# Semaphore rework in a hand-synchronised RNN plus mixture-of-experts kernel: output-store gating and the ordering of the constant tiles ahead of the first statistics matmul

A Trainium2 kernel in raw Bass, reviewed for correctness before it was run.

## The reference

~~~python
import numpy as np
import jax
import jax.numpy as jnp
def _softmax(x, axis=-1):
    return jax.nn.softmax(x, axis=axis)
def _gelu(x):
    return jax.nn.gelu(x, approximate=True)
def _silu(x):
    return jax.nn.silu(x)
def _sigmoid(x):
    return jax.nn.sigmoid(x)
def _layernorm(x, axis=-1, eps=1e-05):
    m = jnp.mean(x, axis=axis, keepdims=True)
    v = jnp.var(x, axis=axis, keepdims=True)
    return (x - m) / jnp.sqrt(v + eps)
def _scatter_add(tgt, idx, src, axis=0):
    return tgt.at[idx].add(src)
def _segment_sum(src, seg, n):
    return jax.ops.segment_sum(src, seg, n)
kernel_name = 'mk_adaln_ffn_d1_seqx_r8_c1958a'
def setup_inputs(seed: int=0):
    np.random.seed(seed)
    _w = jnp.asarray
    def _rec_inputs():
        import jax
        import jax.numpy as jnp
        _rk = jax.random.key(seed)
        x = -0.000125 + 0.9999 * jax.random.normal(jax.random.fold_in(_rk, 1), (32, 32, 128), jnp.float32)
        _lenS = 32 - jax.random.randint(jax.random.fold_in(_rk, 7), (32,), 0, max(1, 32 // 4) + 1, jnp.int32)
        _lenS2 = 32 - jax.random.randint(jax.random.fold_in(_rk, 8), (32,), 0, max(1, 32 // 4) + 1, jnp.int32)
        cond_1024 = -0.00493535 + 1.00056 * jax.random.normal(jax.random.fold_in(_rk, 11), (32, 128), jnp.float32)
        return (x, cond_1024)
    x, cond_1024 = _rec_inputs()
    def _L0_cond_setup():
        import jax, jax.numpy as jnp
        import numpy as np
        N, T, D, H = (64, 64, 128, 128)
        key = jax.random.key(seed)
        k1, k2, k3, k4 = jax.random.split(key, 4)
        x = jax.random.normal(k1, (N, T, D), dtype=jnp.float32)
        h0 = jax.random.normal(k2, (N, H), dtype=jnp.float32)
        Wx = jax.random.normal(k3, (D, H), dtype=jnp.float32) / jnp.sqrt(jnp.float32(D))
        Wh = jax.random.normal(k4, (H, H), dtype=jnp.float32) / jnp.sqrt(jnp.float32(H))
        b = jnp.zeros((H,), dtype=jnp.float32)
        return {'x': x, 'h0': h0, 'Wx': Wx, 'Wh': Wh, 'b': b}
    _L0_cond_all = _L0_cond_setup()
    _L0_cond_in = {k: v for k, v in _L0_cond_all.items() if k in ('Wx', 'Wh', 'b')}
    del _L0_cond_all
    def _L0_ffn_setup():
        import jax, jax.numpy as jnp
        import numpy as np
        H = 128
        I = 128
        E = 16
        K = 4
        LIMIT = 7.0
        ALPHA = 1.702
        EPS = 1e-05
        key = jax.random.key(seed)
        ks = jax.random.split(key, 8)
        x = jax.random.normal(ks[0], (2, 64, H), dtype=jnp.float32)
        norm_scale = jnp.ones((H,), dtype=jnp.float32)
        wg = jax.random.normal(ks[1], (H, E), dtype=jnp.float32) * 0.02
        bg = jax.random.normal(ks[2], (E,), dtype=jnp.float32) * 0.02
        w1 = jax.random.normal(ks[3], (E, H, 2 * I), dtype=jnp.float32) * 0.02
        b1 = jax.random.normal(ks[4], (E, 2 * I), dtype=jnp.float32) * 0.02
        w2 = jax.random.normal(ks[5], (E, I, H), dtype=jnp.float32) * 0.02
        b2 = jax.random.normal(ks[6], (E, H), dtype=jnp.float32) * 0.02
        return {'x': x, 'norm_scale': norm_scale, 'wg': wg, 'bg': bg, 'w1': w1, 'b1': b1, 'w2': w2, 'b2': b2}
    _L0_ffn_all = _L0_ffn_setup()
    _L0_ffn_in = {k: v for k, v in _L0_ffn_all.items() if k in ('norm_scale', 'wg', 'bg', 'w1', 'b1', 'w2', 'b2')}
    del _L0_ffn_all
    return {'x': x, 'cond_1024': cond_1024, 'L0_cond_Wx': _L0_cond_in['Wx'], 'L0_cond_Wh': _L0_cond_in['Wh'], 'L0_cond_b': _L0_cond_in['b'], 'L0_ffn_norm_scale': _L0_ffn_in['norm_scale'], 'L0_ffn_wg': _L0_ffn_in['wg'], 'L0_ffn_bg': _L0_ffn_in['bg'], 'L0_ffn_w1': _L0_ffn_in['w1'], 'L0_ffn_b1': _L0_ffn_in['b1'], 'L0_ffn_w2': _L0_ffn_in['w2'], 'L0_ffn_b2': _L0_ffn_in['b2']}
def reference(x, cond_1024, L0_cond_Wx, L0_cond_Wh, L0_cond_b, L0_ffn_norm_scale, L0_ffn_wg, L0_ffn_bg, L0_ffn_w1, L0_ffn_b1, L0_ffn_w2, L0_ffn_b2):
    import jax
    import jax.numpy as jnp
    def _L0_cond_ref(x, h0, Wx, Wh, b):
        import jax, jax.numpy as jnp
        import numpy as np
        N, T, D, H = (64, 64, 128, 128)
        xw = jnp.einsum('ntd,dh->nth', x, Wx) + b
        def step(prev_h, xw_t):
            next_h = jnp.tanh(xw_t + prev_h @ Wh)
            return (next_h, next_h)
        _, hs = jax.lax.scan(step, h0, jnp.swapaxes(xw, 0, 1))
        return jnp.swapaxes(hs, 0, 1)
    def _L0_ffn_ref(x, norm_scale, wg, bg, w1, b1, w2, b2):
        import jax, jax.numpy as jnp
        import numpy as np
        H = 128
        I = 128
        E = 16
        K = 4
        LIMIT = 7.0
        ALPHA = 1.702
        EPS = 1e-05
        shape = x.shape
        xf = x.reshape(-1, shape[-1])
        xn = xf * jax.lax.rsqrt(jnp.mean(xf * xf, axis=-1, keepdims=True) + EPS) * norm_scale
        logits = xn @ wg + bg
        vals, idx = jax.lax.top_k(logits, K)
        gates = jax.nn.softmax(vals, axis=-1)
        gate_full = jnp.einsum('tke,tk->te', jax.nn.one_hot(idx, E, dtype=gates.dtype), gates)
        h = jnp.einsum('th,ehd->etd', xn, w1) + b1[:, None, :]
        a = jnp.minimum(h[..., ::2], LIMIT)
        b = jnp.clip(h[..., 1::2], -LIMIT, LIMIT)
        s = a * jax.nn.sigmoid(ALPHA * a) * (b + 1.0)
        y = jnp.einsum('eti,eih->eth', s, w2) + b2[:, None, :]
        t = jnp.einsum('eth,te->th', y, gate_full)
        return x + t.reshape(shape)
    x = x + _L0_ffn_ref(_L0_cond_ref(x, cond_1024, L0_cond_Wx, L0_cond_Wh, L0_cond_b), L0_ffn_norm_scale, L0_ffn_wg, L0_ffn_bg, L0_ffn_w1, L0_ffn_b1, L0_ffn_w2, L0_ffn_b2)
    return x
_drawn_inputs = setup_inputs
def setup_inputs(seed=0):
    import zlib
    import numpy as np
    out = dict(_drawn_inputs(seed))
    spreads = {'L0_cond_b': (0.0, 0.1), 'L0_ffn_norm_scale': (1.0, 0.6)}
    factors = {'L0_ffn_wg': 4.586,
     'L0_ffn_bg': 8.0,
     'L0_ffn_w1': 4.882,
     'L0_ffn_b1': 8.0,
     'L0_ffn_w2': 4.819,
     'L0_ffn_b2': 6.78}
    for name, (base, spread) in spreads.items():
        noise = np.random.default_rng([zlib.crc32(name.encode()), seed]).standard_normal(out[name].shape)
        drawn = base * np.exp(spread * noise) if base else spread * noise
        out[name] = jnp.asarray(drawn.astype(out[name].dtype))
    for name, factor in factors.items():
        out[name] = (out[name] * factor).astype(out[name].dtype)
    return out
~~~

## The kernel before

This version failed with a data race:

~~~text
RaceCondition: Single-core race (core 0)
READ(ones) without proper synchronization with prior op WRITE(ones) which is Pool instruction #9, but this READ is only synchronized with Pool instructions through #7.
Prior Instruction I-94 :  PL Memset out=[dt.float32@ones_set:[[1, 128], [1, 1]]] mode=Const constant=1065353216 
Current Instruction I-1344 :  PE Matmult wait:S[m_read]>=2 out=[dt.float32@psM_set:[[512, 128], [1, 1]]] in=[dt.float32@ones_set:[[1, 128], [1, 1]], dt.float32@sq_set:[[1024, 128], [1, 128]]] start_tensor_calc=True stop_tensor_calc=True tile_size=(128, 128) tile_position=(0, 0) 
~~~

~~~python
import concourse.bass as bass
from concourse import mybir
from contextlib import ExitStack
def adaln_rnn_moe_kernel(nc, x, cond, wx, wh, b, norm_scale, wg, bg, w1, b1, w2, b2, out):
    F32 = mybir.dt.float32
    F32R = mybir.dt.float32r
    U32 = mybir.dt.uint32
    ALU = mybir.AluOpType
    ACT = mybir.ActivationFunctionType
    AX = mybir.AxisListType
    N, T, D = x.shape
    E, H, I2 = w1.shape
    P = 128
    W = 512
    K = 4
    LIMIT, EPS = 7.0, 1e-05
    TL = P // N
    NT = N * T // P
    NG = 4
    EG = E // NG
    HI, LO, HI2 = 0, 32, 64
    GR = HI2 + E
    CHUNKS = [1, 1, 2, 4]
    NC = len(CHUNKS)
    TILE0 = [sum(CHUNKS[:c]) for c in range(NC + 1)]
    EXPERTS = [W // (n * P) for n in CHUNKS]
    UNIT0 = [sum(E // r for r in EXPERTS[:c]) for c in range(NC + 1)]
    NU = UNIT0[NC]
    LAG = 3
    SUM_DEPTH = 5
    HEAD = TL
    STEP_SLOTS = 3
    STATS = [None, 2, 5, 11]
    RSTD = [None, 3, 6, 12]
    GATES = [0, 4, 7, 13]
    GATES_T = [0, 4, 8, 15]
    ROWS_OUT = [8, 13, 20, None]
    ctx = ExitStack()
    with ctx:
        def sb(name, shape, dt=F32):
            return ctx.enter_context(nc.sbuf_tensor(name, shape, dt))
        def pb(name):
            return ctx.enter_context(nc.psum_tensor(name, [P, W], F32))
        def sem(name):
            return ctx.enter_context(nc.semaphore(name))
        rows = sb("rows", [N + 2, D])
        wx_sb = sb("wx_sb", [D, H])
        wh_sb = sb("wh_sb", [H, H])
        x_sb = sb("x_sb", [P, NT, D])
        b1_sb = sb("b1_sb", [LO + E, I2])
        wg_sb = sb("wg_sb", [H, E])
        bg_sb = sb("bg_sb", [P, E])
        b2_sb = sb("b2_sb", [HI2 + E, H])
        w1_sb = sb("w1_sb", [H, E, I2])
        w2_sb = sb("w2_sb", [P, E, H])
        ident = sb("ident", [P, P])
        zeros = sb("zeros", [P, P])
        ones = sb("ones", [P, 1])
        neg_half = sb("neg_half", [P, 1])
        euler = sb("euler", [P, NT * K])
        limit_col = sb("limit_col", [P, 1])
        iota_e = sb("iota_e", [P, E])
        pair_id = sb("pair_id", [P, E])
        select = sb("select", [P, E, P], F32R)
        wg_scaled = sb("wg_scaled", [H, E])
        b_col = sb("b_col", [P, 2])
        lim_b1a = sb("lim_b1a", [P, E])
        one_b1b = sb("one_b1b", [P, E])
        b1_hi = sb("b1_hi", [LO + E, I2], F32R)
        b1_rows = sb("b1_rows", [P, 2, P], F32R)
        b2_hi = sb("b2_hi", [HI2 + E, H], F32R)
        b2_rows = sb("b2_rows", [P, H], F32R)
        w1_hi = sb("w1_hi", [H, E, 2, P], F32R)
        w1_lo = sb("w1_lo", [H, E, 2, P], F32R)
        w2_hi = sb("w2_hi", [P, E, H], F32R)
        w2_lo = sb("w2_lo", [P, E, H], F32R)
        xT = sb("xT", [D, NT * P])
        hT = sb("hT", [H, (T + 1) * N])
        xh = sb("xh", [H, NT * P])
        sq = sb("sq", [H, NT * P])
        xn = sb("xn", [H, NT * P])
        xn_hi = sb("xn_hi", [H, NT * P], F32R)
        xn_lo = sb("xn_lo", [H, NT * P], F32R)
        meansq = sb("meansq", [P, NT])
        rstd = sb("rstd", [P, NT])
        raw = sb("raw", [P, NT, E])
        logits = sb("logits", [P, NT, E])
        top = sb("top", [P, NT, 8])
        top_i = sb("top_i", [P, NT, 8], U32)
        top_f = sb("top_f", [P, NT, K])
        diff = sb("diff", [P, NT, K])
        expo = sb("expo", [P, NT, K])
        den = sb("den", [P, NT])
        inv = sb("inv", [P, NT])
        gate_k = sb("gate_k", [P, NT, K])
        hot = sb("hot", [P, NT, E, K])
        gates = sb("gates", [P, NT, E])
        gate_parts = sb("gate_parts", [P, NT, GR], F32R)
        gT = sb("gT", [P, NT * P], F32R)
        relu_a = sb("relu_a", [P, 2, W])
        swish = sb("swish", [P, 3, W])
        lin0 = sb("lin0", [P, 2, W])
        lin = sb("lin", [P, 2, W])
        act = sb("act", [P, 2, W])
        actg = sb("actg", [P, 3, W])
        act_hi = sb("act_hi", [P, SUM_DEPTH, W], F32R)
        act_lo = sb("act_lo", [P, SUM_DEPTH, W], F32R)
        yT = sb("yT", [P, NT * P])
        y_sb = sb("y_sb", [P, NT, D])
        psA = [pb("psA0"), pb("psA1")]
        psB = [pb("psB0"), pb("psB1")]
        psG, psY, psR, psM = pb("psG"), pb("psY"), pb("psR"), pb("psM")
        rows_loaded = sem("rows_loaded")
        x0_loaded = sem("x0_loaded")
        x_loaded = sem("x_loaded")
        wx_loaded = sem("wx_loaded")
        wh_loaded = sem("wh_loaded")
        b1_loaded = sem("b1_loaded")
        wg_loaded = sem("wg_loaded")
        bg_loaded = sem("bg_loaded")
        b2_loaded = sem("b2_loaded")
        w1_loaded = [sem(f"w1_loaded{g}") for g in range(NG)]
        w2_loaded = [sem(f"w2_loaded{g}") for g in range(NG)]
        ident_ready = sem("ident_ready")
        consts_ready = sem("consts_ready")
        cond_ready = sem("cond_ready")
        x_t = sem("x_t")
        xT_ready = sem("xT_ready")
        wg_ready = sem("wg_ready")
        b1_rows_ready = sem("b1_rows_ready")
        b2_rows_ready = sem("b2_rows_ready")
        b1_cols_ready = sem("b1_cols_ready")
        select_ready = sem("select_ready")
        w1_ready = sem("w1_ready")
        w2_hi_ready = sem("w2_hi_ready")
        w2_ready = sem("w2_ready")
        m_mm = sem("m_mm")
        m_read = sem("m_read")
        step_mm = sem("step_mm")
        step_done = sem("step_done")
        sq_ready = sem("sq_ready")
        xh_ready = sem("xh_ready")
        rstd_ready = sem("rstd_ready")
        xn_ready = sem("xn_ready")
        diff_ready = sem("diff_ready")
        expo_ready = sem("expo_ready")
        parts_ready = sem("parts_ready")
        gT_ready = sem("gT_ready")
        a_mm = sem("a_mm")
        b_mm = sem("b_mm")
        g_mm = sem("g_mm")
        y_mm = sem("y_mm")
        relu_done = sem("relu_done")
        swish_done = sem("swish_done")
        lin0_done = sem("lin0_done")
        lin_done = sem("lin_done")
        act_done = sem("act_done")
        actg_done = sem("actg_done")
        hi_done = sem("hi_done")
        lo_done = sem("lo_done")
        yT_ready = sem("yT_ready")
        y_ready = sem("y_ready")
        stored = sem("stored")
        dve_chain = sem("dve_chain")
        pool_chain = sem("pool_chain")
        block = ctx.enter_context(nc.Block())
        x_v = x.rearrange("n (j s) d -> s n j d", s=TL)
        out_v = out.rearrange("n (j s) d -> s n j d", s=TL)
        w1_v = w1.rearrange("e h i -> h e i")
        w2_v = w2.rearrange("e i h -> i e h")
        def cols(c):
            return slice(TILE0[c] * P, TILE0[c + 1] * P)
        def hcols(c):
            return slice(N + TILE0[c] * P, N + TILE0[c + 1] * P)
        def tiles(c):
            return slice(TILE0[c], TILE0[c + 1])
        def unit(u):
            c = max(k for k in range(NC) if UNIT0[k] <= u)
            return c, (u - UNIT0[c]) * EXPERTS[c], EXPERTS[c]
        def steps_at(u, slot):
            t = HEAD + STEP_SLOTS * u + slot
            return [t] if u < NU and t < T else []
        def step_psum(t):
            return psR[:, (t % TL) * N:(t % TL + 1) * N]
        def chunk_at(table, v):
            return [c for c in range(NC) if table[c] is not None and table[c] == v]
        def psM_turn(what):
            order = ["rows", "b1", ("stats", 0), ("rstd", 0), ("gates", 0)]
            later = []
            for c in range(NC):
                if c:
                    later += [(STATS[c], 1, ("stats", c)), (RSTD[c], 2, ("rstd", c)), (GATES_T[c], 1, ("gates", c))]
                if ROWS_OUT[c] is not None:
                    later.append((ROWS_OUT[c], 2, ("out", c)))
            later.sort(key=lambda k: k[:2])
            order += [k[2] for k in later] + [("out", NC - 1)]
            return order.index(what) + 1
        @block.sync
        def _(sp):
            sp.dma_start(rows[0:N, :], cond).then_inc(rows_loaded, 16)
            sp.dma_start(wx_sb[:, :], wx).then_inc(wx_loaded, 16)
            sp.dma_start(wh_sb[:, :], wh).then_inc(wh_loaded, 16)
            sp.dma_start(rows[N:N + 1, :], b.rearrange("(a n) -> a n", a=1)).then_inc(rows_loaded, 16)
            sp.dma_start(rows[N + 1:N + 2, :], norm_scale.rearrange("(a n) -> a n", a=1)).then_inc(rows_loaded, 16)
            for g in range(NG):
                ge = slice(g * EG, (g + 1) * EG)
                sp.dma_start(w1_sb[:, ge, :], w1_v[:, ge, :]).then_inc(w1_loaded[g], 16)
                sp.dma_start(w2_sb[:, ge, :], w2_v[:, ge, :]).then_inc(w2_loaded[g], 16)
            for c in range(NC):
                sp.wait_ge(y_ready, c + 1)
                for s in range(TL):
                    sp.dma_start(out_v[s][:, tiles(c), :], y_sb[s * N:(s + 1) * N, tiles(c), :]).then_inc(stored, 16)
            sp.wait_ge(stored, 16 * TL * NC)
        @block.gpsimd
        def _(pool):
            chain = [0]
            def link(ins):
                chain[0] += 1
                ins.then_inc(pool_chain, 1)
                pool.wait_ge(pool_chain, chain[0])
            link(nc.gpsimd.memset(zeros[:, :], 0.0))
            nc.gpsimd.affine_select(out=ident[:, :], in_=zeros[:, :], compare_op=ALU.not_equal, fill=1.0, base=0,
                                    pattern=[[-1, P]], channel_multiplier=1).then_inc(ident_ready, 1)
            pool.dma_start(wg_sb[:, :], wg).then_inc(wg_loaded, 16)
            nc.gpsimd.memset(ones[:, :], 1.0)
            nc.gpsimd.memset(neg_half[:, :], -0.5)
            nc.gpsimd.memset(euler[:, :], 2.718281828459045)
            nc.gpsimd.memset(limit_col[:, :], LIMIT)
            nc.gpsimd.iota(iota_e[:, :], pattern=[[1, E]], base=0, channel_multiplier=0,
                           allow_small_or_imprecise_dtypes=True).then_inc(consts_ready, 1)
            for r in (HI, LO):
                pool.dma_start(b1_sb[r:r + E, :], b1).then_inc(b1_loaded, 16)
            for r in (HI, LO, HI2):
                pool.dma_start(b2_sb[r:r + E, :], b2).then_inc(b2_loaded, 16)
            pool.dma_start(bg_sb[:, :], bg.partition_broadcast(P)).then_inc(bg_loaded, 16)
            def power_rstd(c):
                pool.wait_ge(m_read, psM_turn(("stats", c)))
                nc.gpsimd.tensor_tensor(rstd[:, tiles(c)], meansq[:, tiles(c)],
                                        neg_half[:, :].to_broadcast([P, CHUNKS[c]]), ALU.pow).then_inc(rstd_ready, 1)
            def power_expo(c):
                pool.wait_ge(diff_ready, c + 1)
                nc.gpsimd.tensor_tensor(expo[:, tiles(c), :].rearrange("p j k -> p (j k)"),
                                        euler[:, 0:K * CHUNKS[c]], diff[:, tiles(c), :].rearrange("p j k -> p (j k)"),
                                        ALU.pow).then_inc(expo_ready, 1)
            def split_w2(g):
                ge = slice(g * EG, (g + 1) * EG)
                pool.wait_ge(w2_hi_ready, g + 1)
                nc.gpsimd.tensor_tensor(w2_lo[:, ge, :], w2_sb[:, ge, :], w2_hi[:, ge, :].bitcast(F32),
                                        ALU.subtract).then_inc(w2_ready, 1)
            def add_residuals(c):
                pool.wait_ge(step_done, TL * TILE0[c + 1])
                pool.wait_ge(xT_ready, 3)
                nc.gpsimd.tensor_tensor(xh[:, cols(c)], xT[:, cols(c)], hT[:, hcols(c)], ALU.add).then_inc(xh_ready, 1)
            power_rstd(0)
            split_w2(0)
            power_expo(0)
            for v in range(NU + 3):
                if 1 <= v <= NU:
                    u = v - 1
                    pool.wait_ge(lin0_done, u + 1)
                    if u >= 2:
                        pool.wait_ge(act_done, u - 1)
                    nc.gpsimd.tensor_scalar(lin[:, u % 2, :], lin0[:, u % 2, :], LIMIT + 1.0, 1.0 - LIMIT,
                                            ALU.min, ALU.max).then_inc(lin_done, 1)
                if 2 <= v <= NU + 1:
                    u = v - 2
                    pool.wait_ge(hi_done, u + 1)
                    if u >= SUM_DEPTH:
                        pool.wait_ge(y_mm, u - SUM_DEPTH + 1)
                    nc.gpsimd.tensor_tensor(act_lo[:, u % SUM_DEPTH, :], actg[:, u % 3, :],
                                            act_hi[:, u % SUM_DEPTH, :].bitcast(F32),
                                            ALU.subtract).then_inc(lo_done, 1)
                if 0 <= v <= 2:
                    split_w2(v + 1)
                for c in chunk_at(STATS, v):
                    power_rstd(c)
                for c in chunk_at(RSTD, v):
                    power_expo(c)
                    if c == 1:
                        add_residuals(0)
                    add_residuals(c)
        @block.scalar
        def _(acte):
            for s in range(TL):
                acte.dma_start(x_sb[s * N:(s + 1) * N, 0:1, :], x_v[s][:, 0:1, :]).then_inc(x0_loaded, 16)
            for s in range(TL):
                acte.dma_start(x_sb[s * N:(s + 1) * N, 1:NT, :], x_v[s][:, 1:NT, :]).then_inc(x_loaded, 16)
            acte.wait_ge(ident_ready, 1)
            nc.scalar.activation(act[:, 0, 0:1], zeros[:, 0:1], ACT.Gelu_apprx_sigmoid)
            def tanh(t):
                acte.wait_ge(step_mm, t + 1)
                nc.scalar.activation(hT[:, (t + 1) * N:(t + 2) * N], step_psum(t), ACT.Tanh,
                                     bias=b_col[:, 0:1]).then_inc(step_done, 1)
            def w2_high(g):
                ge = slice(g * EG, (g + 1) * EG)
                acte.wait_ge(w2_loaded[g], 16)
                nc.scalar.activation(w2_hi[:, ge, :], w2_sb[:, ge, :], ACT.Copy).then_inc(w2_hi_ready, 1)
            acte.wait_ge(cond_ready, 1)
            for t in range(HEAD):
                tanh(t)
            acte.wait_ge(consts_ready, 1)
            w2_high(0)
            for u in range(NU):
                c, e0, r = unit(u)
                if u == UNIT0[NC - 1]:
                    acte.wait_ge(b1_cols_ready, 1)
                acte.wait_ge(a_mm, u + 1)
                if u >= 2:
                    acte.wait_ge(swish_done, u - 1)
                nc.scalar.activation(relu_a[:, u % 2, :], psA[u % 2][:, :], ACT.Relu, scale=-1.0,
                                     bias=limit_col[:, :] if r > 1 else lim_b1a[:, e0:e0 + 1]).then_inc(relu_done, 1)
                for t in steps_at(u, 0):
                    tanh(t)
                acte.wait_ge(relu_done, u + 1)
                if u >= 3:
                    acte.wait_ge(act_done, u - 2)
                nc.scalar.activation(swish[:, u % 3, :], relu_a[:, u % 2, :], ACT.Gelu_apprx_sigmoid, scale=-1.0,
                                     bias=limit_col[:, :]).then_inc(swish_done, 1)
                for t in steps_at(u, 1):
                    tanh(t)
                acte.wait_ge(b_mm, u + 1)
                if u >= 2:
                    acte.wait_ge(lin_done, u - 1)
                nc.scalar.activation(lin0[:, u % 2, :], psB[u % 2][:, :], ACT.Identity,
                                     bias=ones[:, :] if r > 1 else one_b1b[:, e0:e0 + 1]).then_inc(lin0_done, 1)
                for t in steps_at(u, 2):
                    tanh(t)
                if u < 3:
                    w2_high(u + 1)
        @block.vector
        def _(dve):
            chain = [0]
            def link(ins):
                chain[0] += 1
                ins.then_inc(dve_chain, 1)
                dve.wait_ge(dve_chain, chain[0])
            def square(c):
                dve.wait_ge(step_done, TL * TILE0[c + 1])
                nc.vector.tensor_tensor(sq[:, cols(c)], hT[:, hcols(c)], hT[:, hcols(c)], ALU.mult).then_inc(sq_ready, 1)
            def stats(c):
                n = CHUNKS[c]
                dve.wait_ge(m_mm, psM_turn(("stats", c)))
                nc.vector.tensor_copy(raw[:, tiles(c), :], psM[:, 16:16 + n * E].rearrange("p (j e) -> p j e", e=E))
                nc.vector.tensor_scalar(meansq[:, tiles(c)], psM[:, 0:n], 1.0 / H, EPS, ALU.mult,
                                        ALU.add).then_inc(m_read, 1)
            def normalise(c):
                dve.wait_ge(m_mm, psM_turn(("rstd", c)))
                m = psM_turn(("rstd", c))
                nc.vector.scalar_tensor_tensor(xn[:, cols(c)], hT[:, hcols(c)], b_col[:, 1:2],
                                               psM[:, 0:CHUNKS[c] * P], ALU.mult, ALU.mult).then_inc(m_read, 1)
                dve.wait_ge(m_read, m)
                link(nc.vector.tensor_copy(xn_hi[:, cols(c)], xn[:, cols(c)]))
                nc.vector.tensor_tensor(xn_lo[:, cols(c)], xn[:, cols(c)], xn_hi[:, cols(c)].bitcast(F32),
                                        ALU.subtract).then_inc(xn_ready, 1)
            def route(c):
                ts = range(TILE0[c], TILE0[c + 1])
                dve.wait_ge(rstd_ready, c + 1)
                for j in ts:
                    last = nc.vector.scalar_tensor_tensor(logits[:, j, :], raw[:, j, :], rstd[:, j:j + 1], bg_sb[:, :],
                                                          ALU.mult, ALU.add)
                link(last)
                for j in ts:
                    last = nc.vector.max(top[:, j, :], logits[:, j, :])
                link(last)
                nc.vector.tensor_tensor(diff[:, tiles(c), :], top[:, tiles(c), 0:K],
                                        top[:, tiles(c), 0:1].to_broadcast([P, CHUNKS[c], K]),
                                        ALU.subtract).then_inc(diff_ready, 1)
                for j in ts:
                    last = nc.vector.max_index(top_i[:, j, :], top[:, j, :], logits[:, j, :])
                link(last)
                link(nc.vector.tensor_copy(top_f[:, tiles(c), :], top_i[:, tiles(c), 0:K]))
                for j in ts:
                    last = nc.vector.tensor_tensor(
                        hot[:, j, :, :], iota_e[:, :].rearrange("p (e o) -> p e o", o=1).to_broadcast([P, E, K]),
                        top_f[:, j:j + 1, :].to_broadcast([P, E, K]), ALU.is_equal)
                link(last)
            def make_gates(c):
                cj = tiles(c)
                dve.wait_ge(expo_ready, c + 1)
                link(nc.vector.tensor_reduce(den[:, cj], expo[:, cj, :], AX.X, ALU.add))
                link(nc.vector.reciprocal(inv[:, cj], den[:, cj]))
                link(nc.vector.tensor_tensor(
                    gate_k[:, cj, :], expo[:, cj, :],
                    inv[:, cj].rearrange("p (j o) -> p j o", o=1).to_broadcast([P, CHUNKS[c], K]), ALU.mult))
                for j in range(TILE0[c], TILE0[c + 1]):
                    last = nc.vector.tensor_tensor(hot[:, j, :, :], hot[:, j, :, :],
                                                   gate_k[:, j:j + 1, :].to_broadcast([P, E, K]), ALU.mult)
                link(last)
                link(nc.vector.tensor_reduce(gates[:, cj, :], hot[:, cj, :, :], AX.X, ALU.add))
                link(nc.vector.tensor_copy(gate_parts[:, cj, HI:HI + E], gates[:, cj, :]))
                nc.vector.tensor_copy(gate_parts[:, cj, HI2:HI2 + E], gates[:, cj, :])
                nc.vector.tensor_tensor(gate_parts[:, cj, LO:LO + E], gates[:, cj, :],
                                        gate_parts[:, cj, HI:HI + E].bitcast(F32),
                                        ALU.subtract).then_inc(parts_ready, 1)
            def copy_gates(c):
                m = psM_turn(("gates", c))
                dve.wait_ge(m_mm, m)
                nc.vector.tensor_copy(gT[0:GR, cols(c)], psM[0:GR, 0:CHUNKS[c] * P]).then_inc(m_read, 1)
            def split_w1(g):
                ge = slice(g * EG, (g + 1) * EG)
                src = w1_sb[:, ge, :].rearrange("h e (i a) -> h e a i", a=2)
                dve.wait_ge(w1_loaded[g], 16)
                for a in range(2):
                    last = nc.vector.tensor_copy(w1_hi[:, ge, a, :], src[:, :, a, :])
                link(last)
                for a in range(2):
                    last = nc.vector.tensor_tensor(w1_lo[:, ge, a, :], src[:, :, a, :],
                                                   w1_hi[:, ge, a, :].bitcast(F32), ALU.subtract)
                last.then_inc(w1_ready, 1)
            def add_h(c):
                dve.wait_ge(y_mm, UNIT0[c + 1])
                dve.wait_ge(xh_ready, c + 1)
                nc.vector.tensor_tensor(yT[:, cols(c)], xh[:, cols(c)], psY[:, 0:CHUNKS[c] * P],
                                        ALU.add).then_inc(yT_ready, 1)
            def copy_rows(c):
                m = psM_turn(("out", c))
                dve.wait_ge(m_mm, m)
                nc.vector.tensor_copy(y_sb[:, tiles(c), :], psM[:, 0:CHUNKS[c] * P]
                                      .rearrange("p (j d) -> p j d", d=D)).then_inc(m_read, 1)
                dve.wait_ge(m_read, m)
                nc.vector.tensor_copy(sq[0:1, 0:1], xn[0:1, 0:1]).then_inc(y_ready, 1)
            nc.vector.memset(b1_rows[:, :, :].bitcast(F32), 0.0)
            nc.vector.memset(b2_rows[:, :].bitcast(F32), 0.0)
            nc.vector.memset(gate_parts[:, :, :].bitcast(F32), 0.0)
            link(nc.vector.memset(gT[:, :].bitcast(F32), 0.0))
            dve.wait_ge(ident_ready, 1)
            link(nc.vector.tensor_tensor(pair_id[:, :], ident[:, HI:HI + E], ident[:, LO:LO + E], ALU.add))
            nc.vector.tensor_copy(select[:, :, :], pair_id[:, :].rearrange("p (e o) -> p e o", o=1)
                                  .to_broadcast([P, E, P])).then_inc(select_ready, 1)
            dve.wait_ge(m_mm, psM_turn("rows"))
            nc.vector.tensor_copy(hT[:, 0:N], psM[:, 0:N])
            nc.vector.tensor_copy(b_col[:, :], psM[:, N:N + 2]).then_inc(m_read, 1)
            dve.wait_ge(m_read, psM_turn("rows"))
            dve.wait_ge(wg_loaded, 16)
            nc.vector.tensor_scalar(wg_scaled[:, :], wg_sb[:, :], b_col[:, 1:2], None, ALU.mult).then_inc(cond_ready, 1)
            dve.wait_ge(x_t, 1)
            nc.vector.tensor_copy(xT[:, 0:P], psB[0][:, 0:P]).then_inc(xT_ready, 1)
            dve.wait_ge(x_t, 2)
            nc.vector.tensor_copy(xT[:, P:4 * P], psB[1][:, 0:3 * P]).then_inc(xT_ready, 1)
            dve.wait_ge(x_t, 3)
            nc.vector.tensor_copy(xT[:, 4 * P:NT * P], psG[:, 0:(NT - 4) * P]).then_inc(xT_ready, 1)
            split_w1(0)
            dve.wait_ge(b1_loaded, 32)
            src = b1_sb[:, :].rearrange("e (i a) -> e a i", a=2)
            link(nc.vector.tensor_copy(b1_hi[0:E, :], b1_sb[0:E, :]))
            link(nc.vector.tensor_copy(b1_hi[LO:LO + E, :], b1_sb[LO:LO + E, :]))
            nc.vector.tensor_copy(b1_rows[0:E, :, :], src[0:E, :, :])
            nc.vector.tensor_tensor(b1_rows[LO:LO + E, :, :], src[LO:LO + E, :, :],
                                    b1_hi[LO:LO + E, :].rearrange("e (i a) -> e a i", a=2).bitcast(F32),
                                    ALU.subtract).then_inc(b1_rows_ready, 1)
            dve.wait_ge(m_mm, psM_turn("b1"))
            nc.vector.tensor_scalar(lim_b1a[:, :], psM[:, 0:E], -1.0, LIMIT, ALU.mult, ALU.add)
            nc.vector.tensor_scalar(one_b1b[:, :], psM[:, E:2 * E], 1.0, None, ALU.add).then_inc(m_read, 1)
            square(0)
            stats(0)
            dve.wait_ge(consts_ready, 1)
            dve.wait_ge(bg_loaded, 16)
            route(0)
            normalise(0)
            split_w1(1)
            make_gates(0)
            dve.wait_ge(b2_loaded, 48)
            for r in (HI, LO, HI2):
                last = nc.vector.tensor_copy(b2_hi[r:r + E, :], b2_sb[r:r + E, :])
            link(last)
            nc.vector.tensor_copy(b2_rows[HI:HI + E, :], b2_sb[HI:HI + E, :])
            nc.vector.tensor_copy(b2_rows[LO:LO + E, :], b2_sb[LO:LO + E, :])
            nc.vector.tensor_tensor(b2_rows[HI2:HI2 + E, :], b2_sb[HI2:HI2 + E, :],
                                    b2_hi[HI2:HI2 + E, :].bitcast(F32), ALU.subtract).then_inc(b2_rows_ready, 1)
            copy_gates(0)
            split_w1(2)
            for v in range(NU + 3):
                for c in range(NC - 1):
                    if v == UNIT0[c + 1] + LAG:
                        add_h(c)
                if 1 <= v <= NU:
                    u = v - 1
                    dve.wait_ge(lin_done, u + 1)
                    dve.wait_ge(swish_done, u + 1)
                    if u >= 2:
                        dve.wait_ge(actg_done, u - 1)
                    nc.vector.tensor_tensor(act[:, u % 2, :], lin[:, u % 2, :], swish[:, u % 3, :],
                                            ALU.mult).then_inc(act_done, 1)
                if 2 <= v <= NU + 1:
                    u = v - 2
                    dve.wait_ge(actg_done, u + 1)
                    if u >= SUM_DEPTH:
                        dve.wait_ge(y_mm, u - SUM_DEPTH + 1)
                    nc.vector.tensor_copy(act_hi[:, u % SUM_DEPTH, :], actg[:, u % 3, :]).then_inc(hi_done, 1)
                if 1 <= v <= NU:
                    u = v - 1
                    dve.wait_ge(g_mm, u + 1)
                    dve.wait_ge(act_done, u + 1)
                    if u >= 3:
                        dve.wait_ge(lo_done, u - 2)
                    nc.vector.tensor_tensor(actg[:, u % 3, :], act[:, u % 2, :], psG[:, :],
                                            ALU.mult).then_inc(actg_done, 1)
                if v == 0:
                    split_w1(3)
                for c in chunk_at(STATS, v + 1):
                    square(c)
                for c in chunk_at(STATS, v):
                    stats(c)
                for c in chunk_at(RSTD, v):
                    route(c)
                    normalise(c)
                for c in chunk_at(GATES, v):
                    if c:
                        make_gates(c)
                for c in chunk_at(GATES_T, v):
                    if c:
                        copy_gates(c)
                for c in chunk_at(ROWS_OUT, v):
                    copy_rows(c)
            add_h(NC - 1)
            copy_rows(NC - 1)
        @block.tensor
        def _(pe):
            def turn(what):
                if psM_turn(what) > 1:
                    pe.wait_ge(m_read, psM_turn(what) - 1)
            def transpose_x(j0, n, bank):
                for j in range(j0, j0 + n):
                    last = nc.tensor.transpose(bank[:, (j - j0) * P:(j - j0 + 1) * P], x_sb[:, j, :], ident[:, :])
                last.then_inc(x_t, 1)
            def step(t):
                if t:
                    pe.wait_ge(step_done, t)
                if t % TL == 0:
                    j = t // TL
                    pe.wait_ge(xT_ready, 1 if j == 0 else 2 if j < 4 else 3)
                    nc.tensor.matmul(psR[:, 0:P], wx_sb[:, :], xT[:, j * P:(j + 1) * P], start=True, stop=True,
                                     skip_group_check=True)
                nc.tensor.matmul(step_psum(t), wh_sb[:, :], hT[:, t * N:(t + 1) * N], start=False, stop=True,
                                 skip_group_check=True).then_inc(step_mm, 1)
            def stats(c):
                pe.wait_ge(sq_ready, c + 1)
                turn(("stats", c))
                for k in range(CHUNKS[c]):
                    j = TILE0[c] + k
                    nc.tensor.matmul(psM[:, k:k + 1], sq[:, j * P:(j + 1) * P], ones[:, :], start=True, stop=True)
                for k in range(CHUNKS[c]):
                    j = TILE0[c] + k
                    last = nc.tensor.matmul(psM[:, 16 + k * E:16 + (k + 1) * E], hT[:, N + j * P:N + (j + 1) * P],
                                            wg_scaled[:, :], start=True, stop=True)
                last.then_inc(m_mm, 1)
            def lay_rstd(c):
                pe.wait_ge(rstd_ready, c + 1)
                turn(("rstd", c))
                for k in range(CHUNKS[c]):
                    last = nc.tensor.transpose(psM[:, k * P:(k + 1) * P],
                                               rstd[:, TILE0[c] + k:TILE0[c] + k + 1].to_broadcast([P, P]), ident[:, :])
                last.then_inc(m_mm, 1)
            def transpose_gates(c):
                pe.wait_ge(parts_ready, c + 1)
                turn(("gates", c))
                for k in range(CHUNKS[c]):
                    last = nc.tensor.transpose(psM[0:GR, k * P:(k + 1) * P],
                                               gate_parts[:, TILE0[c] + k, :].bitcast(F32), ident[:, :])
                last.then_inc(m_mm, 1)
            def up(u, a, bank, done):
                c, e0, r = unit(u)
                n = CHUNKS[c] * P
                if r > 1:
                    rhs = select[:, e0:e0 + r, :]
                    if CHUNKS[c] > 1:
                        rhs = rhs.rearrange("p e (o m) -> p e o m", o=1).to_broadcast([P, r, CHUNKS[c], P])
                    nc.tensor.matmul(bank[:, :], b1_rows[:, a, :], rhs, start=True, stop=False, skip_group_check=True)
                for k in range(r):
                    o = bank[:, k * n:(k + 1) * n]
                    for m, (w, x_part) in enumerate(((w1_hi, xn_hi), (w1_lo, xn_hi), (w1_hi, xn_lo))):
                        last = nc.tensor.matmul(o, w[:, e0 + k, a, :], x_part[:, cols(c)], start=(m == 0 and r == 1),
                                                stop=(m == 2), skip_group_check=True)
                last.then_inc(done, 1)
            def lay_gates(u):
                c, e0, r = unit(u)
                n = CHUNKS[c] * P
                if u == UNIT0[c]:
                    pe.wait_ge(m_read, psM_turn(("gates", c)))
                if u >= 1:
                    pe.wait_ge(actg_done, u)
                for k in range(r):
                    last = nc.tensor.matmul(psG[:, k * n:(k + 1) * n], select[:, e0 + k, :], gT[:, cols(c)],
                                            start=True, stop=True)
                last.then_inc(g_mm, 1)
            def down(u):
                c, e0, r = unit(u)
                n = CHUNKS[c] * P
                if u == UNIT0[c]:
                    if c:
                        pe.wait_ge(yT_ready, c)
                    nc.tensor.matmul(psY[:, 0:n], b2_rows[:, :], gT[:, cols(c)], start=True, stop=False)
                pe.wait_ge(lo_done, u + 1)
                if c == 0:
                    pe.wait_ge(w2_ready, e0 // EG + 1)
                for k in range(r):
                    for m, (w, part) in enumerate(((w2_hi, act_hi), (w2_lo, act_hi), (w2_hi, act_lo))):
                        last = nc.tensor.matmul(psY[:, 0:n], w[:, e0 + k, :], part[:, u % SUM_DEPTH, k * n:(k + 1) * n],
                                                start=False, stop=(e0 + k == E - 1 and m == 2))
                last.then_inc(y_mm, 1)
            def transpose_out(c):
                pe.wait_ge(yT_ready, c + 1)
                turn(("out", c))
                for k in range(CHUNKS[c]):
                    j = TILE0[c] + k
                    last = nc.tensor.transpose(psM[:, k * P:(k + 1) * P], yT[:, j * P:(j + 1) * P], ident[:, :])
                last.then_inc(m_mm, 1)
            pe.wait_ge(ident_ready, 1)
            pe.wait_ge(rows_loaded, 48)
            nc.tensor.transpose(psM[:, 0:N + 2], rows[:, :], ident[0:N + 2, 0:N + 2]).then_inc(m_mm, 1)
            pe.wait_ge(x0_loaded, 16 * TL)
            transpose_x(0, 1, psB[0])
            pe.wait_ge(wx_loaded, 16)
            pe.wait_ge(wh_loaded, 16)
            pe.wait_ge(cond_ready, 1)
            for t in range(HEAD):
                step(t)
                if t == 0:
                    pe.wait_ge(x_loaded, 16 * TL)
                    transpose_x(1, 3, psB[1])
                if t == 1:
                    transpose_x(4, NT - 4, psG)
                if t == 2:
                    pe.wait_ge(b1_loaded, 32)
                    turn("b1")
                    for a in range(2):
                        last = nc.tensor.transpose(psM[:, a * E:(a + 1) * E], b1_sb[0:E, a::2], ident[0:E, 0:E])
                    last.then_inc(m_mm, 1)
            stats(0)
            lay_rstd(0)
            pe.wait_ge(select_ready, 1)
            pe.wait_ge(b1_rows_ready, 1)
            for v in range(NU + LAG):
                if v < NU:
                    c, e0, r = unit(v)
                    if c == 0:
                        pe.wait_ge(w1_ready, e0 // EG + 1)
                    if v == UNIT0[c]:
                        pe.wait_ge(xn_ready, c + 1)
                    if v >= 2:
                        pe.wait_ge(relu_done, v - 1)
                    up(v, 0, psA[v % 2], a_mm)
                    for t in steps_at(v, 0):
                        step(t)
                    if v >= 2:
                        pe.wait_ge(lin0_done, v - 1)
                    up(v, 1, psB[v % 2], b_mm)
                    for t in steps_at(v, 1):
                        step(t)
                if v == 0:
                    transpose_gates(0)
                    pe.wait_ge(b2_rows_ready, 1)
                for c in chunk_at(STATS, v):
                    stats(c)
                for c in chunk_at(GATES_T, v):
                    if c:
                        transpose_gates(c)
                if 1 <= v <= NU:
                    lay_gates(v - 1)
                if v >= LAG:
                    down(v - LAG)
                for t in steps_at(v, 2):
                    step(t)
                for c in chunk_at(RSTD, v):
                    lay_rstd(c)
                for c in chunk_at(ROWS_OUT, v):
                    transpose_out(c)
            transpose_out(NC - 1)
_INS = ["x", "cond_1024", "L0_cond_Wx", "L0_cond_Wh", "L0_cond_b", "L0_ffn_norm_scale", "L0_ffn_wg", "L0_ffn_bg",
        "L0_ffn_w1", "L0_ffn_b1", "L0_ffn_w2", "L0_ffn_b2"]
def kernel(**inputs):
    import numpy as _np
    import concourse.bacc as _bacc
    from concourse import mybir as _mybir
    from concourse.bass_utils import run_bass_kernel_spmd as _run
    nc = _bacc.Bacc("TRN2", target_bir_lowering=False, num_devices=1)
    arrays, args = {}, []
    for name in _INS:
        a = _np.ascontiguousarray(inputs[name])
        arrays[f"in_{name}"] = a
        args.append(nc.dram_tensor(f"in_{name}", a.shape, _mybir.dt.from_np(a.dtype), kind="ExternalInput").ap())
    out = nc.dram_tensor("out", inputs["x"].shape, _mybir.dt.float32, kind="ExternalOutput").ap()
    adaln_rnn_moe_kernel(nc, *args, out)
    r = _run(nc, [arrays], core_ids=[0])
    return r.results[0]["out"]
~~~

## The change

The kernel runs a 32-step tanh RNN and a top-4-of-16 expert FFN in one program over five engines. Tokens are cut into chunks of 1, 1, 2 and 4 tiles, so expert work on early chunks overlaps the recurrence. The change makes the tensor queue wait for `consts_ready` before `stats(0)` reads the `ones` column. It also drops the `y_ready` semaphore and its dummy copy, and gates the output stores on the `m_read` count that the PSUM evacuation already raises.

~~~diff
--- before.py
+++ after.py
@@ -158,9 +158,8 @@
         actg_done = sem("actg_done")
         hi_done = sem("hi_done")
         lo_done = sem("lo_done")
         yT_ready = sem("yT_ready")
-        y_ready = sem("y_ready")
         stored = sem("stored")
         dve_chain = sem("dve_chain")
         pool_chain = sem("pool_chain")
         block = ctx.enter_context(nc.Block())
@@ -206,9 +205,9 @@
                 ge = slice(g * EG, (g + 1) * EG)
                 sp.dma_start(w1_sb[:, ge, :], w1_v[:, ge, :]).then_inc(w1_loaded[g], 16)
                 sp.dma_start(w2_sb[:, ge, :], w2_v[:, ge, :]).then_inc(w2_loaded[g], 16)
             for c in range(NC):
-                sp.wait_ge(y_ready, c + 1)
+                sp.wait_ge(m_read, psM_turn(("out", c)))
                 for s in range(TL):
                     sp.dma_start(out_v[s][:, tiles(c), :], y_sb[s * N:(s + 1) * N, tiles(c), :]).then_inc(stored, 16)
             sp.wait_ge(stored, 16 * TL * NC)
         @block.gpsimd
@@ -416,10 +415,8 @@
                 m = psM_turn(("out", c))
                 dve.wait_ge(m_mm, m)
                 nc.vector.tensor_copy(y_sb[:, tiles(c), :], psM[:, 0:CHUNKS[c] * P]
                                       .rearrange("p (j d) -> p j d", d=D)).then_inc(m_read, 1)
-                dve.wait_ge(m_read, m)
-                nc.vector.tensor_copy(sq[0:1, 0:1], xn[0:1, 0:1]).then_inc(y_ready, 1)
             nc.vector.memset(b1_rows[:, :, :].bitcast(F32), 0.0)
             nc.vector.memset(b2_rows[:, :].bitcast(F32), 0.0)
             nc.vector.memset(gate_parts[:, :, :].bitcast(F32), 0.0)
             link(nc.vector.memset(gT[:, :].bitcast(F32), 0.0))
@@ -625,8 +622,9 @@
                     turn("b1")
                     for a in range(2):
                         last = nc.tensor.transpose(psM[:, a * E:(a + 1) * E], b1_sb[0:E, a::2], ident[0:E, 0:E])
                     last.then_inc(m_mm, 1)
+            pe.wait_ge(consts_ready, 1)
             stats(0)
             lay_rstd(0)
             pe.wait_ge(select_ready, 1)
             pe.wait_ge(b1_rows_ready, 1)
~~~

## The check

The check is the build for the chip, then a run in the instruction-level simulator with its race detector on. The run must end, and the outputs must be finite and agree with the reference within bounds. The ways it can end:

A. it passes
B. a data race: two accesses to the same memory (SBUF, PSUM or DRAM) that nothing orders, a PSUM bank conflict among them
C. a semaphore race: a wait that different increments can meet, or an increment or clear that is not ordered with a wait and can change what the wait sees
D. deadlock or hang: instructions wait on each other for ever, whether the build finds the cycle, the simulator stops, or the run times out
E. NaN or inf turns up in an output or on the way
F. wrong values: finite, but they differ from the reference by more than the check allows
G. a read of memory that was never written or still holds another tile's data, or an access out of bounds
H. the build refuses the kernel: no space, an operand or instruction that the hardware rules do not allow, or a check of the builder such as low-precision accumulation
I. the chip stops the program with an error

## The review, before the run

**The reported race.** `pe.wait_ge(consts_ready, 1)` now precedes `stats(0)`. The increment sits on `iota`, after the `ones`, `neg_half`, `euler` and `limit_col` memsets in Pool order, so `ones` is ordered. Pool's own read of `neg_half` is ordered too: Pool waits `m_read>=3`, which follows `m_mm>=3`, which follows this wait.

**Stores on `m_read`.** `psM_turn` gives rows 1, b1 2, stats0 3, rstd0 4, gates0 5, stats1 6, rstd1 7, gates1 8, stats2 9, rstd2 10, gates2 11, out0 12, stats3 13, rstd3 14, out1 15, gates3 16, out2 17, out3 18. PE raises `m_mm` and DVE raises `m_read` in that order, one engine each. The `y_sb` copy carries the increment SP waits for, so the removal is sound.

**Checked and safe through the early units**
- `psA`/`psB` reuse: `relu_done` and `lin0_done` at `v - 1`. The x transposes in `psB` and `psG` are drained through `xT_ready` and `m_read>=5`.
- `psR`: step t waits `step_done>=t`, and tanh waits `step_mm>=t+1`.
- `relu_a`, `swish`, `lin0`, `lin`, `act`, `actg`, `act_hi` and `act_lo`: each reuse distance matches its wait.
- DVE read-after-write uses `link` or a wait on `m_read`, `act_done` or `actg_done`. `raw` is ordered through Pool's `rstd_ready`.
- `gT` rows 80 and up, and the gaps in `gate_parts`, `b1_rows` and `b2_rows`, are memset first.
- Numerics: the hi/lo splits, the sigmoid-approximated GELU for `a*sigmoid(1.702a)`, and the clamp to [-6, 8] after adding 1 match the reference.

**Least trusted place: chunk 1's gates at v = 4.** `GATES[1]` and `GATES_T[1]` are both 4.
- PE at v = 4 runs `up(4)` and then `transpose_gates(1)`, which starts with `pe.wait_ge(parts_ready, c + 1)`, so it needs 2. Only afterwards does it reach `lay_gates(v - 1)`, which raises `g_mm` from 3 to 4.
- DVE at v = 4 runs `act(3)` and `hi(2)`, then for u = 3 executes `dve.wait_ge(g_mm, u + 1)`, so it needs 4. Only later in that trip does it run `make_gates(1)`, the sole source of the second `parts_ready`.

PE waits for DVE's `parts_ready` and DVE waits for PE's `g_mm`. Both queues are in order, so neither can move. ACT then stalls at `tanh(18)`, whose matmul is in PE's slot 2 of v = 4. Pool stalls on `hi_done>=4`, and SP never sees `m_read>=12`.

The other chunks avoid this. Chunk 0 makes its gates before the loop. Chunk 2 makes them at 7 and transposes at 8; chunk 3 at 13 and 15. Stats are safe because `square(c)` runs one trip early.

**A second stop behind it.** ACT executes `acte.wait_ge(b1_cols_ready, 1)` at u = 16, and no instruction increments `b1_cols_ready`. The copy that writes `one_b1b` raises only `m_read`. Repairing v = 4 alone would still leave ACT waiting for ever.

**Could something fail earlier?** Following every access from `stats(0)` to v = 4 finds each cross-engine pair ordered directly or transitively, and no uninitialised read. The operand forms are unchanged from a version that built and simulated as far as `stats(0)`.

Chances: A 1%, B 4%, C 1%, D 91%, E 0.5%, F 0.5%, G 0.5%, H 1%, I 0.5%.

Forecast: D

## The result

The version deadlocked.

~~~text
DeadlockException: Deadlock detected!
simulate(): machine quiescent with 8 timeline(s) still parked — deadlock:
  core 0 I-147: parked on SemWait { wait: SyncWait { sync_type: semaphore, id: 152, ant_name: Some("hi_done"), wait_mode: sem_ge_imm, wait_value: Some(4), wait_reg: None }, receive_overhead_ns: 35 }
  core 0 I-149: parked on DeviceAcquire { device: Engine { engine: Pool, component: WAIT_STAGE }, role: OTHER, parts: DeviceParts { mask: 65535, mode: 0 } }
  core 0 I-151: parked on DeviceAcquire { device: Engine { engine: Pool, component: WAIT_STAGE }, role: OTHER, parts: DeviceParts { mask: 65535, mode: 0 } }
  core 0 I-1564: parked on SemWait { wait: SyncWait { sync_type: semaphore, id: 140, ant_name: Some("parts_ready"), wait_mode: sem_ge_imm, wait_value: Some(2), wait_reg: None }, receive_overhead_ns: 12 }
  core 0 I-423: parked on SemWait { wait: SyncWait { sync_type: semaphore, id: 132, ant_name: Some("step_mm"), wait_mode: sem_ge_imm, wait_value: Some(19), wait_reg: None }, receive_overhead_ns: 8 }
  core 0 I-425: parked on DeviceAcquire { device: Engine { engine: Activation, component: WAIT_STAGE }, role: OTHER, parts: DeviceParts { mask: 65535, mode: 0 } }
  core 0 I-66: parked on SemWait { wait: SyncWait { sync_type: semaphore, id: 131, ant_name: Some("m_read"), wait_mode: sem_ge_imm, wait_value: Some(12), wait_reg: None }, receive_overhead_ns: 0 }
  core 0 I-855: parked on SemWait { wait: SyncWait { sync_type: semaphore, id: 144, ant_name: Some("g_mm"), wait_mode: sem_ge_imm, wait_value: Some(4), wait_reg: None }, receive_overhead_ns: 11 }
  Core 0: PE waits for DVE, DVE waits for PE.
  Core 0: PE is stuck at I-1564 (EventSemaphore, just before kernel.py:555): parts_ready (Sem140) is 1 and must be >= 2. DVE I-873 (TensorTensor, kernel.py:391) would add 1, but comes 10 instructions after I-855, where DVE is stuck; 2 more instructions would add to it.
  Core 0: DVE is stuck at I-855 (EventSemaphore, just before kernel.py:493): g_mm (Sem144) is 3 and must be >= 4. PE I-1570 (Matmult, kernel.py:580) would add 1, but comes 5 instructions after I-1564, where PE is stuck; 28 more instructions would add to it.
  Core 0: ACT is stuck at I-423 (Activation, kernel.py:291): step_mm (Sem132) is 18 and must be >= 19. PE I-1586 (Matmult, kernel.py:531) would add 1, but comes 19 instructions after I-1564, where PE is stuck; 13 more instructions would add to it.
[cut]
~~~

## The repair

A later version passed the same check. Against the failing version:

~~~diff
--- before.py
+++ after.py
@@ -33,8 +33,8 @@
     STATS = [None, 2, 5, 11]
     RSTD = [None, 3, 6, 12]
     GATES = [0, 4, 7, 13]
-    GATES_T = [0, 4, 8, 15]
-    ROWS_OUT = [8, 13, 20, None]
+    GATES_T = [0, 4, 7, 14]
+    ROWS_OUT = [8, 15, 20, None]
     ctx = ExitStack()
     with ctx:
         def sb(name, shape, dt=F32):
@@ -129,7 +129,6 @@
         wg_ready = sem("wg_ready")
         b1_rows_ready = sem("b1_rows_ready")
         b2_rows_ready = sem("b2_rows_ready")
-        b1_cols_ready = sem("b1_cols_ready")
         select_ready = sem("select_ready")
         w1_ready = sem("w1_ready")
         w2_hi_ready = sem("w2_hi_ready")
@@ -188,7 +187,7 @@
             later = []
             for c in range(NC):
                 if c:
-                    later += [(STATS[c], 1, ("stats", c)), (RSTD[c], 2, ("rstd", c)), (GATES_T[c], 1, ("gates", c))]
+                    later += [(STATS[c], 1, ("stats", c)), (RSTD[c], 2, ("rstd", c)), (GATES_T[c], 2, ("gates", c))]
                 if ROWS_OUT[c] is not None:
                     later.append((ROWS_OUT[c], 2, ("out", c)))
             later.sort(key=lambda k: k[:2])
@@ -302,7 +301,7 @@
             for u in range(NU):
                 c, e0, r = unit(u)
                 if u == UNIT0[NC - 1]:
-                    acte.wait_ge(b1_cols_ready, 1)
+                    acte.wait_ge(m_read, psM_turn("b1"))
                 acte.wait_ge(a_mm, u + 1)
                 if u >= 2:
                     acte.wait_ge(swish_done, u - 1)
@@ -470,6 +469,11 @@
                 for c in range(NC - 1):
                     if v == UNIT0[c + 1] + LAG:
                         add_h(c)
+                for c in chunk_at(GATES_T, v - 1):
+                    if c:
+                        copy_gates(c)
+                for c in chunk_at(ROWS_OUT, v - 1):
+                    copy_rows(c)
                 if 1 <= v <= NU:
                     u = v - 1
                     dve.wait_ge(lin_done, u + 1)
@@ -504,11 +508,6 @@
                 for c in chunk_at(GATES, v):
                     if c:
                         make_gates(c)
-                for c in chunk_at(GATES_T, v):
-                    if c:
-                        copy_gates(c)
-                for c in chunk_at(ROWS_OUT, v):
-                    copy_rows(c)
             add_h(NC - 1)
             copy_rows(NC - 1)
         @block.tensor
@@ -650,9 +649,6 @@
                     pe.wait_ge(b2_rows_ready, 1)
                 for c in chunk_at(STATS, v):
                     stats(c)
-                for c in chunk_at(GATES_T, v):
-                    if c:
-                        transpose_gates(c)
                 if 1 <= v <= NU:
                     lay_gates(v - 1)
                 if v >= LAG:
@@ -661,6 +657,9 @@
                     step(t)
                 for c in chunk_at(RSTD, v):
                     lay_rstd(c)
+                for c in chunk_at(GATES_T, v):
+                    if c:
+                        transpose_gates(c)
                 for c in chunk_at(ROWS_OUT, v):
                     transpose_out(c)
             transpose_out(NC - 1)
~~~

## Which parts matter

Each of these was run through the same check:

- the repair without its part at lines 132 to 132 (from `b1_cols_ready = sem("b1_cols_ready")`) of the failing version: passed the check
- the repair without its part at lines 507 to 511 (from `for c in chunk_at(GATES_T, v):`) of the failing version: failed with a data race ("RaceCondition: Single-core race (core 0) / WRITE(gT) without proper synchronization with prior op WRITE(gT) which is DVE instruction #94, but this WRITE is only synchronized with DVE instructions through #93. / Prior Instruction I-875 : DVE TensorCopy wait:S[m_mm]>=8 out=[dt.float32r@gT_set+128:[[1024, 80], [1, 128]]] in=[dt.float32@psM_set:[[512, 80], [1, 128]]]  update:S[m_read]++1")
- only the part of the repair at lines 36 to 37 (from `GATES_T = [0, 4, 8, 15]`) of the failing version: deadlocked, as before
- only the part of the repair at lines 191 to 305 (from `later += [(STATS[c], 1, ("stats", c)), (RSTD[c], 2, ("rstd", c)), (GAT`) of the failing version: deadlocked, as before
- only the part of the repair at lines 473 to 473 (from `if 1 <= v <= NU:`) of the failing version: deadlocked, as before
- only the part of the repair at lines 507 to 511 (from `for c in chunk_at(GATES_T, v):`) of the failing version: deadlocked, as before

## Why

The fault lies in lines that the change did not touch. `GATES` and `GATES_T` both hold 4 for chunk 1, so its gates are made and transposed in the same trip, v = 4. The two engines order that trip incompatibly.

- **PE at v = 4**: after both `up` calls it enters `transpose_gates(1)`, which starts with `pe.wait_ge(parts_ready, c + 1)`, that is 2. Behind it stands `lay_gates(v - 1)`, that is `lay_gates(3)`, whose last matmul raises `g_mm` from 3 to 4.
- **DVE at v = 4**: after act(3) and hi(2), u = 3 executes `dve.wait_ge(g_mm, u + 1)`, that is 4. Behind it, later in the trip, stands `make_gates(1)`, which raises `parts_ready` from 1 to 2.

So PE waits for an increment that lies behind DVE's wait, and DVE waits for one that lies behind PE's wait. The tool prints these values: `parts_ready (Sem140) is 1 and must be >= 2` and `g_mm (Sem144) is 3 and must be >= 4`.

The other parked engines follow from this.

- ACT waits for `step_mm` 19, which is `tanh(18)`. Step 18 is 4 + 3·4 + 2, slot 2 of PE's v = 4, after `lay_gates`.
- Pool waits for `hi_done` 4, which DVE raises at v = 5.
- SP waits for `m_read` 12, the turn of the first output chunk.

The previous version had the same lines; its race report at the first `ones` read came earlier.

**What removes it.** By the code, the PE hunk does. `transpose_gates` moves from before `lay_gates(v - 1)` to after `lay_rstd`. PE then raises `g_mm` to 4, DVE runs `make_gates(1)`, and PE gets its `parts_ready`. This breaks the cycle itself, so it is a cure. The PE hunk alone was not run.

**What the part runs decide.** Four other parts, each applied alone, still deadlock:
- the table lines 36 to 37;
- lines 191 to 305, the sort key together with the new ACT wait;
- the added DVE copies at 473;
- the deletion at 507 to 511.

Deleting the `b1_cols_ready` declaration is irrelevant, since the repair passes without it.

The deletion at 507 to 511 is needed only because the copies were added again at the top of the next trip. Without it, chunk 1's gates are copied twice. The race report names I-875, which waits for `m_mm` 8 and writes `gT` columns 128 to 255; by the code, the second write is the copy at v = 5. That run also shows DVE past the `g_mm` wait while the old copy lines were still in place.

**A second fault.** `acte.wait_ge(b1_cols_ready, 1)` at u = 16 waits for a semaphore that nothing increments. The repair waits for `m_read` at `psM_turn("b1")` instead, which the `one_b1b` copy raises. By the code this line is needed too; the repair without it was not run.

**Lines that do not bear on the cycle.** With the new tables no two sorted psM entries have the same trip number, so changing the sort key from 1 to 2 changes no turn. By the code, neither the table values nor the move of the DVE copies is needed to break the cycle. A smaller repair would be the PE move plus the ACT wait (not run).

The evidence does not settle whether that smaller repair passes, nor how a run with the wait on `b1_cols_ready` kept would stop.

## On a chip

It would hang on a chip too: PE and DVE would each wait for a semaphore increment that stands behind the other's wait. This rests on the code and on two pages of the Trainium skill: "PSUM — Partial Sum Buffer" says that VectorE's queue is strict FIFO and that matmuls start in program order, and "Debugging Trainium Hangs" lists unsatisfiable semaphore waits as a cause of hangs. No chip run is shown.

## The review in hindsight

The review was right in both letter and place. The deciding step was to set `GATES` beside `GATES_T`, see 4 in both, and write out the order of trip v = 4 on each engine: "PE waits for DVE's `parts_ready` and DVE waits for PE's `g_mm`." It gave the stuck values, 2 for `parts_ready` and 4 for `g_mm`, and the knock-on waits at `tanh(18)`, `hi_done>=4` and `m_read>=12`. The tool printed all of them, `tanh(18)` as a wait for `step_mm` 19.

Comparing the other chunks strengthened the case: chunk 0 makes its gates before the loop, and chunks 2 and 3 transpose one and two trips later. Its finding that the stores may wait on `m_read` is supported by the repaired version, which keeps that wait and passes.

Its second stop, `b1_cols_ready` without an increment, follows from the code, and the repair replaces that wait. No run shown reached it. There is no real flaw in the argument.

## What to carry to other kernels

When two in-order engines exchange results both ways within one loop trip, write each engine's waits and increments for that trip in code order, with numbers. Do it for every entry of the schedule tables, since one entry can deadlock where its neighbours leave a trip between producer and consumer. When a copy is moved to another trip, remove the old one: the run that kept both failed with a write-after-write race on `gT`. Once an early race is cured, read on to the end, because later waits have not yet been exercised.
